# First full version of the fused patch-tokenizer, attention and mixture-of-experts block, with hand-placed semaphores on all engines

A Trainium2 kernel in raw Bass, reviewed for correctness before it was run.

## The reference

~~~python
import numpy as np
import jax
import jax.numpy as jnp
def _softmax(x, axis=-1):
    return jax.nn.softmax(x, axis=axis)
def _gelu(x):
    return jax.nn.gelu(x, approximate=True)
def _silu(x):
    return jax.nn.silu(x)
def _sigmoid(x):
    return jax.nn.sigmoid(x)
def _layernorm(x, axis=-1, eps=1e-05):
    m = jnp.mean(x, axis=axis, keepdims=True)
    v = jnp.var(x, axis=axis, keepdims=True)
    return (x - m) / jnp.sqrt(v + eps)
def _scatter_add(tgt, idx, src, axis=0):
    return tgt.at[idx].add(src)
def _segment_sum(src, seg, n):
    return jax.ops.segment_sum(src, seg, n)
kernel_name = 'mk_vit_tower_postln_d1_tok_img512_r4_b3beee'
def setup_inputs(seed: int=0):
    np.random.seed(seed)
    _w = jnp.asarray
    def _rec_inputs():
        import jax
        import jax.numpy as jnp
        _rk = jax.random.key(seed)
        x = 7.57192e-06 + 1.00007 * jax.random.normal(jax.random.fold_in(_rk, 1), (128, 64, 64, 3), jnp.float32)
        return x
    x = _rec_inputs()
    def _L0_tok_setup():
        import jax, jax.numpy as jnp
        import numpy as np
        B, H, W, C = (64, 224, 224, 3)
        P, D = (16, 128)
        LN_EPS = 0.001
        def _shift4(x):
            pad = lambda a, spec: jnp.pad(a, spec)
            right = pad(x[:, :, :-1, :], ((0, 0), (0, 0), (1, 0), (0, 0)))
            left = pad(x[:, :, 1:, :], ((0, 0), (0, 0), (0, 1), (0, 0)))
            down = pad(x[:, :-1, :, :], ((0, 0), (1, 0), (0, 0), (0, 0)))
            up = pad(x[:, 1:, :, :], ((0, 0), (0, 1), (0, 0), (0, 0)))
            return [right, left, down, up]
        key = jax.random.key(seed)
        k0, k1, k2 = jax.random.split(key, 3)
        x = jax.random.normal(k0, (B, H, W, C), jnp.float32)
        conv_w = jax.random.normal(k1, (P, P, 5 * C, D), jnp.float32) * 0.02
        conv_b = jnp.zeros((D,), jnp.float32)
        gamma = jnp.ones((D,), jnp.float32)
        beta = jnp.zeros((D,), jnp.float32)
        dense_w = jax.random.normal(k2, (D, D), jnp.float32) * 0.02
        dense_b = jnp.zeros((D,), jnp.float32)
        return {'x': x, 'conv_w': conv_w, 'conv_b': conv_b, 'gamma': gamma, 'beta': beta, 'dense_w': dense_w, 'dense_b': dense_b}
    _L0_tok_all = _L0_tok_setup()
    _L0_tok_in = {k: v for k, v in _L0_tok_all.items() if k in ('conv_w', 'conv_b', 'gamma', 'beta', 'dense_w', 'dense_b')}
    del _L0_tok_all
    def _L0_attn_setup():
        import jax, jax.numpy as jnp
        import numpy as np
        B, L, D, H = (2, 1024, 128, 8)
        DK = D // H
        SCALE = 1.0 / float(np.sqrt(DK))
        key = jax.random.key(seed)
        k1, k2, k3 = jax.random.split(key, 3)
        x = jax.random.normal(k1, (B, L, D), dtype=jnp.float32)
        w_qkv = jax.random.normal(k2, (3 * D, D), dtype=jnp.float32) * 0.02
        w_o = jax.random.normal(k3, (D, D), dtype=jnp.float32) * 0.02
        return {'x': x, 'w_qkv': w_qkv, 'w_o': w_o}
    _L0_attn_all = _L0_attn_setup()
    _L0_attn_in = {k: v for k, v in _L0_attn_all.items() if k in ('w_qkv', 'w_o')}
    del _L0_attn_all
    def _L0_ffn_setup():
        import jax, jax.numpy as jnp
        import numpy as np
        G = 4
        EPG = 4
        E = 16
        KG = 2
        K = 2
        GTP = 0.9
        TP = 0.9
        SCALE = 1.0 / float(np.sqrt(G))
        def _routing_weights(xf, Wr, br, Wgate, bgate):
            N = xf.shape[0]
            gp = jax.nn.softmax(xf @ Wr + br, axis=-1)
            order = jnp.argsort(-gp, axis=-1)
            sp_k = jnp.take_along_axis(gp, order, axis=-1)[:, :KG]
            idx_k = order[:, :KG]
            act = jnp.cumsum(sp_k, axis=-1) <= GTP
            act = act.at[:, 0].set(True)
            mp = sp_k * act
            rn = mp / (jnp.sum(mp, axis=-1, keepdims=True) + 1e-09)
            w_group = jnp.zeros((N, G), xf.dtype).at[jnp.arange(N)[:, None], idx_k].set(rn)
            ep = jax.nn.softmax(jnp.einsum('nd,gde->nge', xf, Wgate) + bgate, axis=-1)
            eorder = jnp.argsort(-ep, axis=-1)
            esp = jnp.take_along_axis(ep, eorder, axis=-1)[:, :, :K]
            eidx = eorder[:, :, :K]
            eact = jnp.cumsum(esp, axis=-1) <= TP
            eact = eact.at[:, :, 0].set(True)
            emp = esp * eact
            ern = emp / (jnp.sum(emp, axis=-1, keepdims=True) + 1e-09)
            w_exp = jnp.zeros((N, G, EPG), xf.dtype).at[jnp.arange(N)[:, None, None], jnp.arange(G)[None, :, None], eidx].set(ern)
            return (w_group[:, :, None] * w_exp * SCALE).reshape(N, E)
        key = jax.random.key(seed)
        ks = jax.random.split(key, 6)
        B, T, D, H = (2, 256, 128, 512)
        x = jax.random.normal(ks[0], (B, T, D), jnp.float32)
        Wr = jax.random.normal(ks[1], (D, G), jnp.float32) * 0.02
        br = jnp.zeros((G,), jnp.float32)
        Wgate = jax.random.normal(ks[2], (G, D, EPG), jnp.float32) * 0.02
        bgate = jnp.zeros((G, EPG), jnp.float32)
        W1 = jax.random.normal(ks[3], (E, D, H), jnp.float32) * 0.02
        W3 = jax.random.normal(ks[4], (E, D, H), jnp.float32) * 0.02
        W2 = jax.random.normal(ks[5], (E, H, D), jnp.float32) * 0.02
        return {'x': x, 'Wr': Wr, 'br': br, 'Wgate': Wgate, 'bgate': bgate, 'W1': W1, 'W3': W3, 'W2': W2}
    _L0_ffn_all = _L0_ffn_setup()
    _L0_ffn_in = {k: v for k, v in _L0_ffn_all.items() if k in ('Wr', 'br', 'Wgate', 'bgate', 'W1', 'W3', 'W2')}
    del _L0_ffn_all
    return {'x': x, 'L0_tok_conv_w': _L0_tok_in['conv_w'], 'L0_tok_conv_b': _L0_tok_in['conv_b'], 'L0_tok_gamma': _L0_tok_in['gamma'], 'L0_tok_beta': _L0_tok_in['beta'], 'L0_tok_dense_w': _L0_tok_in['dense_w'], 'L0_tok_dense_b': _L0_tok_in['dense_b'], 'L0_attn_w_qkv': _L0_attn_in['w_qkv'], 'L0_attn_w_o': _L0_attn_in['w_o'], 'L0_ffn_Wr': _L0_ffn_in['Wr'], 'L0_ffn_br': _L0_ffn_in['br'], 'L0_ffn_Wgate': _L0_ffn_in['Wgate'], 'L0_ffn_bgate': _L0_ffn_in['bgate'], 'L0_ffn_W1': _L0_ffn_in['W1'], 'L0_ffn_W3': _L0_ffn_in['W3'], 'L0_ffn_W2': _L0_ffn_in['W2']}
def reference(x, L0_tok_conv_w, L0_tok_conv_b, L0_tok_gamma, L0_tok_beta, L0_tok_dense_w, L0_tok_dense_b, L0_attn_w_qkv, L0_attn_w_o, L0_ffn_Wr, L0_ffn_br, L0_ffn_Wgate, L0_ffn_bgate, L0_ffn_W1, L0_ffn_W3, L0_ffn_W2):
    import jax
    import jax.numpy as jnp
    def _L0_tok_ref(x, conv_w, conv_b, gamma, beta, dense_w, dense_b):
        import jax, jax.numpy as jnp
        import numpy as np
        B, H, W, C = (64, 224, 224, 3)
        P, D = (16, 128)
        LN_EPS = 0.001
        def _shift4(x):
            pad = lambda a, spec: jnp.pad(a, spec)
            right = pad(x[:, :, :-1, :], ((0, 0), (0, 0), (1, 0), (0, 0)))
            left = pad(x[:, :, 1:, :], ((0, 0), (0, 0), (0, 1), (0, 0)))
            down = pad(x[:, :-1, :, :], ((0, 0), (1, 0), (0, 0), (0, 0)))
            up = pad(x[:, 1:, :, :], ((0, 0), (0, 1), (0, 0), (0, 0)))
            return [right, left, down, up]
        xs = jnp.concatenate([x, *_shift4(x)], axis=-1)
        y = jax.lax.conv_general_dilated(xs, conv_w, window_strides=(P, P), padding='VALID', dimension_numbers=('NHWC', 'HWIO', 'NHWC')) + conv_b
        y = y.reshape(y.shape[0], -1, D)
        mu = jnp.mean(y, axis=-1, keepdims=True)
        var = jnp.mean(jnp.square(y - mu), axis=-1, keepdims=True)
        y = (y - mu) * jax.lax.rsqrt(var + LN_EPS) * gamma + beta
        return y @ dense_w + dense_b
    def _L0_attn_ref(x, w_qkv, w_o):
        import jax, jax.numpy as jnp
        import numpy as np
        B, L, D, H = (2, 1024, 128, 8)
        DK = D // H
        SCALE = 1.0 / float(np.sqrt(DK))
        b, l, d = x.shape
        qkv = (x @ w_qkv.T).reshape(b, l, 3, H, DK).transpose(2, 0, 3, 1, 4)
        q, k, v = (qkv[0], qkv[1], qkv[2])
        scores = jnp.einsum('bhld,bhmd->bhlm', q, k) * SCALE
        attn = jax.nn.softmax(scores, axis=-1)
        ctx = jnp.einsum('bhlm,bhmd->bhld', attn, v)
        ctx = ctx.transpose(0, 2, 1, 3).reshape(b, l, d)
        return ctx @ w_o.T
    def _L0_ffn_ref(x, Wr, br, Wgate, bgate, W1, W3, W2):
        import jax, jax.numpy as jnp
        import numpy as np
        G = 4
        EPG = 4
        E = 16
        KG = 2
        K = 2
        GTP = 0.9
        TP = 0.9
        SCALE = 1.0 / float(np.sqrt(G))
        def _routing_weights(xf, Wr, br, Wgate, bgate):
            N = xf.shape[0]
            gp = jax.nn.softmax(xf @ Wr + br, axis=-1)
            order = jnp.argsort(-gp, axis=-1)
            sp_k = jnp.take_along_axis(gp, order, axis=-1)[:, :KG]
            idx_k = order[:, :KG]
            act = jnp.cumsum(sp_k, axis=-1) <= GTP
            act = act.at[:, 0].set(True)
            mp = sp_k * act
            rn = mp / (jnp.sum(mp, axis=-1, keepdims=True) + 1e-09)
            w_group = jnp.zeros((N, G), xf.dtype).at[jnp.arange(N)[:, None], idx_k].set(rn)
            ep = jax.nn.softmax(jnp.einsum('nd,gde->nge', xf, Wgate) + bgate, axis=-1)
            eorder = jnp.argsort(-ep, axis=-1)
            esp = jnp.take_along_axis(ep, eorder, axis=-1)[:, :, :K]
            eidx = eorder[:, :, :K]
            eact = jnp.cumsum(esp, axis=-1) <= TP
            eact = eact.at[:, :, 0].set(True)
            emp = esp * eact
            ern = emp / (jnp.sum(emp, axis=-1, keepdims=True) + 1e-09)
            w_exp = jnp.zeros((N, G, EPG), xf.dtype).at[jnp.arange(N)[:, None, None], jnp.arange(G)[None, :, None], eidx].set(ern)
            return (w_group[:, :, None] * w_exp * SCALE).reshape(N, E)
        B, T, D = x.shape
        xf = x.reshape(-1, D)
        tw = _routing_weights(xf, Wr, br, Wgate, bgate)
        out = jnp.zeros_like(xf)
        for e in range(E):
            h = jax.nn.silu(xf @ W1[e]) * (xf @ W3[e])
            out = out + tw[:, e:e + 1] * (h @ W2[e])
        return out.reshape(B, T, D)
    h = _L0_tok_ref(x, L0_tok_conv_w, L0_tok_conv_b, L0_tok_gamma, L0_tok_beta, L0_tok_dense_w, L0_tok_dense_b)
    h = _layernorm(h + _L0_attn_ref(h, L0_attn_w_qkv, L0_attn_w_o), axis=-1)
    h = _layernorm(h + _L0_ffn_ref(h, L0_ffn_Wr, L0_ffn_br, L0_ffn_Wgate, L0_ffn_bgate, L0_ffn_W1, L0_ffn_W3, L0_ffn_W2), axis=-1)
    return h
_drawn_inputs = setup_inputs
def setup_inputs(seed=0):
    import zlib
    import numpy as np
    out = dict(_drawn_inputs(seed))
    spreads = {'L0_tok_conv_b': (0.0, 0.1),
     'L0_tok_gamma': (1.0, 0.2),
     'L0_tok_beta': (0.0, 0.1),
     'L0_tok_dense_b': (0.0, 0.1),
     'L0_ffn_br': (0.0, 0.8),
     'L0_ffn_bgate': (0.0, 0.8)}
    factors = {'L0_attn_w_qkv': 2.738,
     'L0_ffn_Wr': 8.0,
     'L0_ffn_Wgate': 8.0,
     'L0_ffn_W1': 8.0,
     'L0_ffn_W3': 8.0,
     'L0_ffn_W2': 8.0}
    for name, (base, spread) in spreads.items():
        noise = np.random.default_rng([zlib.crc32(name.encode()), seed]).standard_normal(out[name].shape)
        drawn = base * np.exp(spread * noise) if base else spread * noise
        out[name] = jnp.asarray(drawn.astype(out[name].dtype))
    for name, factor in factors.items():
        out[name] = (out[name] * factor).astype(out[name].dtype)
    return out
~~~

## The kernel

A first version; none has passed the check yet.

The kernel runs the whole tower in one program. It performs a shifted-patch convolution as eight K-chunks, token layer norm and dense projection, 16-token attention through block-diagonal K and V, two-level top-2 routing, and a dense sweep over 16 experts with a final layer norm. Tokens are processed in four quarters of 512 in patch-major order, and PSUM's eight banks are shared between stages under explicit semaphores. The expert phase uses hardware loops with register-valued waits and double-buffered weights. The host only rearranges inputs and places the filter taps; arithmetic on the taps is done on the chip.

~~~python
from contextlib import ExitStack
import concourse.bass as bass
from concourse import mybir
ALU = mybir.AluOpType
ACT = mybir.ActivationFunctionType
AX = mybir.AxisListType
F32 = mybir.dt.float32
P = 128
D = 128
TOKENS = 2048
QT = 512
NQ = TOKENS // QT
TPQ = QT // P
IMG = 16
IPQ = QT // IMG
HEADS = 8
DK = D // HEADS
SCALE = DK ** -0.5
G = 4
EPG = 4
E = G * EPG
GR = G + 1
HID = 512
HC = HID // P
TILES = TOKENS // P
CH = 8
RIM = 96
TOK_EPS = 1e-3
LN_EPS = 1e-5
def build_program(nc, xmain, xrim, taps, wrim, conv_b, gamma, beta, dense_w, dense_b, wqkv_t,
                  wo_t, wroute, broute, w1, w3, w2, out):
    ctx = ExitStack()
    with ctx:
        def sb(name, shape):
            return ctx.enter_context(nc.sbuf_tensor(name, shape, F32))
        def sem(name):
            return ctx.enter_context(nc.semaphore(name))
        bank = [ctx.enter_context(nc.psum_tensor(f"bank{i}", [P, 512], F32)) for i in range(8)]
        CONV, TOKM, NORM, H0T, QB, KB, VB, ST = bank
        VT = [NORM, H0T]
        SC, PT, CTX, ATT = QB, KB, VB, TOKM
        X1T, LG = QB, KB
        ident = sb("ident", [P, P])
        tapsum = sb("tapsum", [P, 5, 6, D])
        wconv = sb("wconv", [P, CH, D])
        convb = sb("convb", [P, 1])
        gam = sb("gam", [P, 1])
        bet = sb("bet", [P, 1])
        dw = sb("dw", [P, D])
        dbcol = sb("dbcol", [P, 1])
        dbrow = sb("dbrow", [P, D])
        wqkv = sb("wqkv", [P, 3 * D])
        wo = sb("wo", [P, D])
        wr = sb("wr", [P, GR * 4])
        br = sb("br", [P, GR * 4])
        mhalf = sb("mhalf", [P, TPQ])
        tril = sb("tril", [P, 4, 4])
        xcol = sb("xcol", [P, 2, CH, QT])
        ycT = sb("ycT", [P, QT])
        st6 = sb("st6", [P, TPQ, 6])
        mv = sb("mv", [P, TPQ, 2])
        rstd = sb("rstd", [P, TPQ])
        st6b = sb("st6b", [P, TPQ, 6])
        mvb = sb("mvb", [P, TPQ, 2])
        rstdb = sb("rstdb", [P, TPQ])
        veps = sb("veps", [P, TPQ])
        vepsb = sb("vepsb", [P, TPQ])
        yn = sb("yn", [P, TPQ, D])
        yT = sb("yT", [P, QT])
        h0 = sb("h0", [P, TPQ, D])
        h0T = sb("h0T", [P, QT])
        qT = sb("qT", [P, QT])
        kT = sb("kT", [P, QT])
        vT = sb("vT", [P, QT])
        kblk = sb("kblk", [P, HEADS, QT])
        vblkT = sb("vblkT", [P, HEADS, QT])
        vblk = sb("vblk", [P, IPQ, D])
        sT = sb("sT", [P, QT])
        sc = sb("sc", [P, TPQ * HEADS, IMG])
        pe_ = sb("probs", [P, TPQ * HEADS, IMG])
        pn = sb("pn", [P, TPQ * HEADS, IMG])
        smax = sb("smax", [P, TPQ * HEADS])
        ssum = sb("ssum", [P, TPQ * HEADS])
        srec = sb("srec", [P, TPQ * HEADS])
        pT = sb("pT", [P, QT])
        ctxT = sb("ctxT", [P, QT])
        res = sb("res", [P, TPQ, D])
        x1 = sb("x1", [P, TILES, D])
        x1T = sb("x1T", [P, TILES * P])
        R = TPQ * GR
        lg = sb("lg", [P, R, 4])
        lmax = sb("lmax", [P, R])
        lsh = sb("lsh", [P, R, 4])
        lex = sb("lex", [P, R, 4])
        lsum = sb("lsum", [P, R])
        lrec = sb("lrec", [P, R])
        gp = sb("gp", [P, R, 4])
        gt = sb("gt", [P, R, 4, 4])
        eq = sb("eq", [P, R, 4, 4])
        eqt = sb("eqt", [P, R, 4, 4])
        gte = sb("gte", [P, R, 4, 4])
        rank = sb("rank", [P, R, 4])
        first = sb("first", [P, R, 4])
        second = sb("second", [P, R, 4])
        psec = sb("psec", [P, R, 4])
        p1 = sb("p1", [P, R])
        p2 = sb("p2", [P, R])
        cum = sb("cum", [P, R])
        keep2 = sb("keep2", [P, R])
        kept = sb("kept", [P, R, 4])
        mask = sb("mask", [P, R, 4])
        mp = sb("mp", [P, R, 4])
        msum = sb("msum", [P, R])
        mrec = sb("mrec", [P, R])
        wn = sb("wn", [P, R, 4])
        tw = sb("tw", [P, TILES, G, EPG])
        w1s = sb("w1s", [P, 2, HID])
        w3s = sb("w3s", [P, 2, HID])
        w2s = sb("w2s", [P, 2, HC, D])
        act = sb("act_", [P, 2, HID])
        gu = sb("gu", [P, 2, HC, P])
        guT = sb("guT", [P, 2, HC, P])
        acc = sb("acc", [P, TILES, D])
        dma_w = sem("dma_w")
        dma_c = sem("dma_c")
        x_in = [sem("x_in0"), sem("x_in1")]
        zeros = sem("zeros")
        ident_ok = sem("ident_ok")
        pool_c = sem("pool_c")
        wconv_ok = sem("wconv_ok")
        conv_ok = sem("conv_ok")
        yct_ok = sem("yct_ok")
        ytok_ok = sem("ytok_ok")
        var_ok = sem("var_ok")
        rstd_ok = sem("rstd_ok")
        yn_ok = sem("yn_ok")
        ynt_ok = sem("ynt_ok")
        yt_ok = sem("yt_ok")
        h0_ps = sem("h0_ps")
        h0t_ps = sem("h0t_ps")
        h0_ok = sem("h0_ok")
        h0t_ok = sem("h0t_ok")
        q_ps = sem("q_ps")
        k_ps = sem("k_ps")
        v_ps = sem("v_ps")
        q_ok = sem("q_ok")
        k_ok = sem("k_ok")
        v_ok = sem("v_ok")
        kblk_in = sem("kblk_in")
        vblk_in = sem("vblk_in")
        vt_ps = sem("vt_ps")
        vt_act = sem("vt_act")
        vt_dve = sem("vt_dve")
        st_ps = sem("st_ps")
        st_ok = sem("st_ok")
        sc_ps = sem("sc_ps")
        sh_ok = sem("sh_ok")
        exp_ok = sem("exp_ok")
        pn_ok = sem("pn_ok")
        pt_ps = sem("pt_ps")
        pt_ok = sem("pt_ok")
        ctx_ps = sem("ctx_ps")
        ctx_ok = sem("ctx_ok")
        att_ps = sem("att_ps")
        x1_ok = sem("x1_ok")
        x1t_ps = sem("x1t_ps")
        x1t_ok = sem("x1t_ok")
        lg_ps = sem("lg_ps")
        lsh_ok = sem("lsh_ok")
        lex_ok = sem("lex_ok")
        pool_s = sem("pool_s")
        dve_s = sem("dve_s")
        w_in = [sem("w_in0"), sem("w_in1")]
        up_ps = sem("up_ps")
        act_ok = sem("act_ok")
        gu_ok = sem("gu_ok")
        gut_ps = sem("gut_ps")
        gut_ok = sem("gut_ok")
        y_ps = sem("y_ps")
        acc_ok = sem("acc_ok")
        fin_ok = sem("fin_ok")
        out_done = sem("out_done")
        NSTEPS = E * TILES
        N_CONST = 12
        block = ctx.enter_context(nc.Block())
        @block.sync
        def _(sp):
            sp.dma_start(tapsum[:, :, :, :], taps).then_inc(dma_w, 16)
            sp.dma_start(wconv[0:RIM, 6:8, :], wrim).then_inc(dma_w, 16)
            def load_x(q, slot):
                sp.dma_start(xcol[:, slot, 0:6, :], xmain[q]).then_inc(x_in[slot], 16)
                sp.dma_start(xcol[0:RIM, slot, 6:8, :], xrim[q]).then_inc(x_in[slot], 16)
            load_x(0, 0)
            load_x(1, 1)
            def blocks(q):
                sp.wait_ge(zeros, 2)
                sp.wait_ge(k_ok, q + 1)
                sp.wait_ge(st_ps, q)
                for h in range(HEADS):
                    sp.dma_start(kblk[DK * h:DK * (h + 1), h, :],
                                 kT[DK * h:DK * (h + 1), :]).then_inc(kblk_in, 16)
                sp.wait_ge(v_ok, q + 1)
                sp.wait_ge(vt_ps, 8 * q)
                for h in range(HEADS):
                    sp.dma_start(vblkT[DK * h:DK * (h + 1), h, :],
                                 vT[DK * h:DK * (h + 1), :]).then_inc(vblk_in, 16)
            for q in range(NQ):
                if q + 2 < NQ:
                    sp.wait_ge(conv_ok, q + 1)
                    load_x(q + 2, q % 2)
                blocks(q)
            for e in range(E):
                if e >= 2:
                    sp.wait_ge(y_ps, (e - 1) * TILES)
                s = e % 2
                sp.dma_start(w1s[:, s, :], w1[e]).then_inc(w_in[s], 16)
                sp.dma_start(w3s[:, s, :], w3[e]).then_inc(w_in[s], 16)
                sp.dma_start(w2s[:, s, :, :], w2[e]).then_inc(w_in[s], 16)
            sp.wait_ge(fin_ok, TILES)
            sp.dma_start(out, acc[:, :, :]).then_inc(out_done, 16)
            sp.wait_ge(out_done, 16)
        @block.gpsimd
        def _(pool):
            pool.memset(ident[:, :], 0.0).then_inc(pool_c, 1)
            pool.wait_ge(pool_c, 1)
            pool.affine_select(out=ident[:, :], in_=ident[:, :], compare_op=ALU.not_equal, fill=1.0,
                               base=0, pattern=[[-1, P]], channel_multiplier=1).then_inc(ident_ok, 1)
            pool.memset(mhalf[:, :], -0.5).then_inc(pool_c, 1)
            pool.memset(tril[:, :, :], 1.0).then_inc(pool_c, 1)
            pool.wait_ge(pool_c, 3)
            pool.affine_select(out=tril[:, :, :], in_=tril[:, :, :], compare_op=ALU.is_gt, fill=0.0,
                               base=0, pattern=[[1, 4], [-1, 4]], channel_multiplier=0).then_inc(ident_ok, 1)
            pool.memset(kblk[:, :, :], 0.0).then_inc(zeros, 1)
            pool.memset(vblkT[:, :, :], 0.0).then_inc(zeros, 1)
            steps = [0]
            def rsqrt(dst, tmp, var, eps):
                pool.tensor_scalar(tmp, var, eps, None, ALU.add).then_inc(pool_s, 1)
                steps[0] += 1
                pool.wait_ge(pool_s, steps[0])
                pool.tensor_tensor(dst, tmp, mhalf[:, :], ALU.pow).then_inc(rstd_ok, 1)
            for q in range(NQ):
                pool.wait_ge(var_ok, 2 * q + 1)
                rsqrt(rstd[:, :], veps[:, :], mv[:, :, 1], TOK_EPS)
                pool.wait_ge(var_ok, 2 * q + 2)
                rsqrt(rstdb[:, :], vepsb[:, :], mvb[:, :, 1], LN_EPS)
            for t in range(NQ):
                pool.wait_ge(var_ok, 2 * NQ + t + 1)
                rsqrt(rstdb[:, :], vepsb[:, :], mvb[:, :, 1], LN_EPS)
        @block.scalar
        def _(ac):
            for dst, src in ((convb[:, :], conv_b), (gam[:, :], gamma), (bet[:, :], beta),
                             (dbcol[:, :], dense_b)):
                ac.dma_start(dst, src.rearrange("(p a) -> p a", a=1)).then_inc(dma_c, 16)
            for dst, src in ((dw, dense_w), (wqkv, wqkv_t), (wo, wo_t), (wr, wroute)):
                ac.dma_start(dst[:, :], src).then_inc(dma_c, 16)
            ac.dma_start(dbrow[:, :], dense_b.partition_broadcast(P)).then_inc(dma_c, 16)
            ac.dma_start(br[:, :], broute.partition_broadcast(P)).then_inc(dma_c, 16)
            ac.wait_ge(dma_c, 160)
            def conv_out(q):
                ac.wait_ge(conv_ok, q + 1)
                if q:
                    ac.wait_ge(ytok_ok, q)
                ac.activation(ycT[:, :], CONV[:, :], ACT.Identity, bias=convb[:, 0:1]).then_inc(yct_ok, 1)
            conv_out(0)
            for q in range(NQ):
                ac.wait_ge(ynt_ok, q + 1)
                ac.activation(yT[:, :], NORM[:, :], ACT.Identity, bias=bet[:, 0:1],
                              scale=gam[:, 0:1]).then_inc(yt_ok, 1)
                ac.wait_ge(h0t_ps, q + 1)
                ac.activation(h0T[:, :], H0T[:, :], ACT.Identity, bias=dbcol[:, 0:1]).then_inc(h0t_ok, 1)
                ac.wait_ge(q_ps, q + 1)
                ac.activation(qT[:, :], QB[:, :], ACT.Copy, scale=SCALE).then_inc(q_ok, 1)
                ac.wait_ge(k_ps, q + 1)
                if q:
                    ac.wait_ge(kblk_in, 128 * q)
                ac.activation(kT[:, :], KB[:, :], ACT.Copy).then_inc(k_ok, 1)
                ac.wait_ge(v_ps, q + 1)
                if q:
                    ac.wait_ge(vblk_in, 128 * q)
                ac.activation(vT[:, :], VB[:, :], ACT.Copy).then_inc(v_ok, 1)
                if q + 1 < NQ:
                    conv_out(q + 1)
                ac.wait_ge(st_ps, q + 1)
                ac.activation(sT[:, :], ST[:, :], ACT.Copy).then_inc(st_ok, 1)
                for j in range(4):
                    ac.wait_ge(vt_ps, 8 * q + 2 * j + 1)
                    if q and j == 0:
                        ac.wait_ge(ctx_ps, q)
                    ac.activation(vblk[:, 8 * j:8 * j + 4, :], VT[0][:, :].rearrange("p (i d) -> p i d", d=D),
                                  ACT.Copy).then_inc(vt_act, 1)
                    if j == 1:
                        ac.wait_ge(sh_ok, q + 1)
                        ac.activation(pe_[:, :, :], sc[:, :, :], ACT.Exp).then_inc(exp_ok, 1)
                ac.wait_ge(pt_ps, q + 1)
                ac.activation(pT[:, :], PT[:, :], ACT.Copy).then_inc(pt_ok, 1)
                ac.wait_ge(ctx_ps, q + 1)
                ac.activation(ctxT[:, :].rearrange("p (m i) -> p m i", i=IPQ),
                              CTX[:, :].rearrange("p (i m) -> p m i", i=IPQ), ACT.Copy).then_inc(ctx_ok, 1)
                ac.wait_ge(x1t_ps, q + 1)
                ac.activation(x1T[:, q * QT:(q + 1) * QT], X1T[:, :], ACT.Copy).then_inc(x1t_ok, 1)
                ac.wait_ge(lsh_ok, q + 1)
                ac.activation(lex[:, :, :], lsh[:, :, :], ACT.Exp).then_inc(lex_ok, 1)
            def silu_of(n, s):
                ac.wait_ge(up_ps, n + 1)
                ac.activation(act[:, s, :], bank[2 * s][:, :], ACT.Silu).then_inc(act_ok, 1)
            def gut_of(n, s):
                ac.wait_ge(gut_ps, n + 1)
                ac.activation(guT[:, s, :, :], bank[4 + s][:, :].rearrange("p (c t) -> p c t", t=P),
                              ACT.Copy).then_inc(gut_ok, 1)
            with ac.Fori(0, NSTEPS // 2) as k:
                for s in range(2):
                    silu_of(k * 2 + s, s)
                    gut_of(k * 2 + s, s)
        @block.vector
        def _(dve):
            N_Q = 0
            c = [0]
            def step(inst):
                inst.then_inc(dve_s, 1)
                c[0] += 1
            def settled():
                dve.wait_ge(dve_s, c[0])
            dve.wait_ge(dma_w, 32)
            tp = [tapsum[:, i, :, :] for i in range(5)]
            step(nc.vector.tensor_tensor(wconv[:, 0:6, :], tp[0], tp[1], ALU.add))
            step(nc.vector.tensor_tensor(tp[2], tp[2], tp[3], ALU.add))
            settled()
            step(nc.vector.tensor_tensor(wconv[:, 0:6, :], wconv[:, 0:6, :], tp[4], ALU.add))
            settled()
            nc.vector.tensor_tensor(wconv[:, 0:6, :], wconv[:, 0:6, :], tp[2], ALU.add).then_inc(wconv_ok, 1)
            dve.wait_ge(dma_c, 160)
            dve.wait_ge(ident_ok, 2)
            def stats(src, st, m):
                for t in range(TPQ):
                    step(nc.vector.bn_stats(st[:, t, :], src(t)))
                settled()
                for t in range(TPQ):
                    last = nc.vector.bn_aggr(m[:, t, :], st[:, t, :])
                    if t < TPQ - 1:
                        step(last)
                last.then_inc(var_ok, 1)
            for q in range(NQ):
                dve.wait_ge(ytok_ok, q + 1)
                stats(lambda t: TOKM[:, t * P:(t + 1) * P], st6, mv)
                dve.wait_ge(rstd_ok, 2 * q + 1)
                for t in range(TPQ):
                    last = nc.vector.tensor_scalar(yn[:, t, :], TOKM[:, t * P:(t + 1) * P], mv[:, t, 0:1],
                                                   rstd[:, t:t + 1], ALU.subtract, ALU.mult)
                last.then_inc(yn_ok, 1)
                dve.wait_ge(h0_ps, q + 1)
                nc.vector.tensor_tensor(h0[:, :, :], TOKM[:, :].rearrange("p (t d) -> p t d", d=D),
                                        dbrow[:, :].unsqueeze(1).to_broadcast([P, TPQ, D]),
                                        ALU.add).then_inc(h0_ok, 1)
                dve.wait_ge(sc_ps, q + 1)
                s3 = SC[:, :].rearrange("p (a m) -> p a m", m=IMG)
                step(nc.vector.tensor_reduce(smax[:, :], s3, AX.X, ALU.max))
                settled()
                nc.vector.tensor_tensor(sc[:, :, :], s3,
                                        smax[:, :].unsqueeze(2).to_broadcast([P, TPQ * HEADS, IMG]),
                                        ALU.subtract).then_inc(sh_ok, 1)
                for j in range(4):
                    dve.wait_ge(vt_ps, 8 * q + 2 * j + 2)
                    if q and j == 0:
                        dve.wait_ge(ctx_ps, q)
                    nc.vector.tensor_copy(vblk[:, 8 * j + 4:8 * j + 8, :],
                                          VT[1][:, :].rearrange("p (i d) -> p i d", d=D)).then_inc(vt_dve, 1)
                    if j == 1:
                        dve.wait_ge(exp_ok, q + 1)
                        step(nc.vector.tensor_reduce(ssum[:, :], pe_[:, :, :], AX.X, ALU.add))
                        settled()
                        step(nc.vector.reciprocal(srec[:, :], ssum[:, :]))
                        settled()
                        nc.vector.tensor_tensor(pn[:, :, :], pe_[:, :, :],
                                                srec[:, :].unsqueeze(2).to_broadcast([P, TPQ * HEADS, IMG]),
                                                ALU.mult).then_inc(pn_ok, 1)
                dve.wait_ge(att_ps, q + 1)
                step(nc.vector.tensor_tensor(res[:, :, :], ATT[:, :].rearrange("p (t d) -> p t d", d=D),
                                             h0[:, :, :], ALU.add))
                settled()
                stats(lambda t: res[:, t, :], st6b, mvb)
                dve.wait_ge(rstd_ok, 2 * q + 2)
                for t in range(TPQ):
                    last = nc.vector.tensor_scalar(x1[:, q * TPQ + t, :], res[:, t, :], mvb[:, t, 0:1],
                                                   rstdb[:, t:t + 1], ALU.subtract, ALU.mult)
                last.then_inc(x1_ok, 1)
                dve.wait_ge(lg_ps, q + 1)
                lv = LG[:, 0:TPQ * GR * 4].rearrange("p (t c) -> p t c", c=GR * 4)
                step(nc.vector.tensor_tensor(lg[:, :, :].rearrange("p (t g) e -> p t (g e)", g=GR), lv,
                                             br[:, :].unsqueeze(1).to_broadcast([P, TPQ, GR * 4]), ALU.add))
                settled()
                step(nc.vector.tensor_reduce(lmax[:, :], lg[:, :, :], AX.X, ALU.max))
                settled()
                b4 = lambda a: a[:, :].unsqueeze(2).to_broadcast([P, R, 4])
                nc.vector.tensor_tensor(lsh[:, :, :], lg[:, :, :], b4(lmax), ALU.subtract).then_inc(lsh_ok, 1)
                dve.wait_ge(lex_ok, q + 1)
                step(nc.vector.tensor_reduce(lsum[:, :], lex[:, :, :], AX.X, ALU.add))
                settled()
                step(nc.vector.reciprocal(lrec[:, :], lsum[:, :]))
                settled()
                step(nc.vector.tensor_tensor(gp[:, :, :], lex[:, :, :], b4(lrec), ALU.mult))
                settled()
                other = gp[:, :, :].unsqueeze(2).to_broadcast([P, R, 4, 4])
                own = gp[:, :, :].unsqueeze(3).to_broadcast([P, R, 4, 4])
                trilb = tril[:, :, :].rearrange("p i j -> p (i j)").unsqueeze(1).to_broadcast([P, R, 16])
                f2 = lambda a: a[:, :, :, :].rearrange("p r i j -> p r (i j)")
                step(nc.vector.tensor_tensor(gt[:, :, :, :], other, own, ALU.is_gt))
                step(nc.vector.tensor_tensor(eq[:, :, :, :], other, own, ALU.is_equal))
                step(nc.vector.tensor_reduce(p1[:, :], gp[:, :, :], AX.X, ALU.max))
                settled()
                step(nc.vector.tensor_tensor(f2(eqt), f2(eq), trilb, ALU.mult))
                settled()
                step(nc.vector.tensor_tensor(f2(gte), f2(gt), f2(eqt), ALU.add))
                settled()
                step(nc.vector.tensor_reduce(rank[:, :, :], gte[:, :, :, :], AX.X, ALU.add))
                settled()
                step(nc.vector.tensor_scalar(first[:, :, :], rank[:, :, :], 0.0, None, ALU.is_equal))
                step(nc.vector.tensor_scalar(second[:, :, :], rank[:, :, :], 1.0, None, ALU.is_equal))
                settled()
                step(nc.vector.tensor_tensor(psec[:, :, :], gp[:, :, :], second[:, :, :], ALU.mult))
                settled()
                step(nc.vector.tensor_reduce(p2[:, :], psec[:, :, :], AX.X, ALU.add))
                settled()
                step(nc.vector.tensor_tensor(cum[:, :], p1[:, :], p2[:, :], ALU.add))
                settled()
                step(nc.vector.tensor_scalar(keep2[:, :], cum[:, :], 0.9, None, ALU.is_le))
                settled()
                step(nc.vector.tensor_tensor(kept[:, :, :], second[:, :, :], b4(keep2), ALU.mult))
                settled()
                step(nc.vector.tensor_tensor(mask[:, :, :], first[:, :, :], kept[:, :, :], ALU.add))
                settled()
                step(nc.vector.tensor_tensor(mp[:, :, :], gp[:, :, :], mask[:, :, :], ALU.mult))
                settled()
                step(nc.vector.tensor_reduce(msum[:, :], mp[:, :, :], AX.X, ALU.add))
                settled()
                step(nc.vector.tensor_scalar(msum[:, :], msum[:, :], 1e-9, None, ALU.add))
                settled()
                step(nc.vector.reciprocal(mrec[:, :], msum[:, :]))
                settled()
                step(nc.vector.tensor_tensor(wn[:, :, :], mp[:, :, :], b4(mrec), ALU.mult))
                settled()
                wv = wn[:, :, :].rearrange("p (t g) e -> p t g e", g=GR)
                for t in range(TPQ):
                    step(nc.vector.scalar_tensor_tensor(
                        out=tw[:, q * TPQ + t, :, :], in0=wv[:, t, 0, :].unsqueeze(2).to_broadcast([P, G, EPG]),
                        scalar=float(G ** -0.5), in1=wv[:, t, 1:GR, :], op0=ALU.mult, op1=ALU.mult))
            step(nc.vector.tensor_copy(acc[:, :, :], x1[:, :, :]))
            settled()
            def gated(n, s):
                dve.wait_ge(act_ok, n + 1)
                nc.vector.tensor_tensor(gu[:, s, :, :].rearrange("p c t -> p (c t)"), act[:, s, :],
                                        bank[2 * s + 1][:, :], ALU.mult).then_inc(gu_ok, 1)
            with dve.Fori(0, E) as e:
                for t in range(TILES):
                    n = e * TILES + t
                    gated(n, t % 2)
                    dve.wait_ge(y_ps, n + 1)
                    dve.wait_ge(acc_ok, n)
                    nc.vector.scalar_tensor_tensor(
                        out=acc[:, t, :], in0=bank[6 + t % 2][:, 0:D],
                        scalar=tw[:, t, :, :].rearrange("p g e -> p (g e)")[:, bass.ds(e, 1)],
                        in1=acc[:, t, :], op0=ALU.mult, op1=ALU.add).then_inc(acc_ok, 1)
            dve.wait_ge(acc_ok, NSTEPS)
            for qq in range(NQ):
                stats(lambda t: acc[:, qq * TPQ + t, :], st6b, mvb)
                dve.wait_ge(rstd_ok, 2 * NQ + qq + 1)
                for t in range(TPQ):
                    i = qq * TPQ + t
                    nc.vector.tensor_scalar(acc[:, i, :], acc[:, i, :], mvb[:, t, 0:1],
                                            rstdb[:, t:t + 1], ALU.subtract, ALU.mult).then_inc(fin_ok, 1)
                dve.wait_ge(fin_ok, (qq + 1) * TPQ)
        @block.tensor
        def _(pe):
            T = nc.tensor
            pe.wait_ge(wconv_ok, 1)
            pe.wait_ge(ident_ok, 1)
            pe.wait_ge(dma_c, 160)
            def conv(q):
                s = q % 2
                pe.wait_ge(x_in[s], 32 * (q // 2 + 1))
                if q:
                    pe.wait_ge(yct_ok, q)
                for ch in range(CH):
                    k = P if ch < 6 else RIM
                    last = T.matmul(CONV[:, :], wconv[0:k, ch, :], xcol[0:k, s, ch, :],
                                    start=(ch == 0), stop=(ch == CH - 1))
                last.then_inc(conv_ok, 1)
            def transposes(dst, src):
                for t in range(TPQ):
                    last = T.transpose(dst[:, t * P:(t + 1) * P], src(t), ident[:, :])
                return last
            tile = lambda a: (lambda t: a[:, t * P:(t + 1) * P])
            heads3 = lambda a: (lambda t: a[:, t * HEADS:(t + 1) * HEADS, :].rearrange("p h m -> p (h m)"))
            of_image = lambda a, i: a[:, :, :].rearrange("p h t -> p (h t)")[:, i:HEADS * QT:IPQ]
            conv(0)
            for q in range(NQ):
                pe.wait_ge(yct_ok, q + 1)
                if q:
                    pe.wait_ge(x1_ok, q)
                transposes(TOKM, tile(ycT)).then_inc(ytok_ok, 1)
                pe.wait_ge(yn_ok, q + 1)
                if q:
                    pe.wait_ge(vt_act, 4 * q)
                    pe.wait_ge(vt_dve, 4 * q)
                transposes(NORM, lambda t: yn[:, t, :]).then_inc(ynt_ok, 1)
                pe.wait_ge(yt_ok, q + 1)
                T.matmul(H0T[:, :], dw[:, :], yT[:, :], start=True, stop=True).then_inc(h0t_ps, 1)
                for t in range(TPQ):
                    last = T.matmul(TOKM[:, t * P:(t + 1) * P], yT[:, t * P:(t + 1) * P], dw[:, :],
                                    start=True, stop=True)
                last.then_inc(h0_ps, 1)
                pe.wait_ge(h0t_ok, q + 1)
                if q:
                    pe.wait_ge(x1t_ok, q)
                    pe.wait_ge(lsh_ok, q)
                for i, (dst, done) in enumerate(((KB, k_ps), (VB, v_ps), (QB, q_ps))):
                    j = (1, 2, 0)[i]
                    T.matmul(dst[:, :], wqkv[:, j * D:(j + 1) * D], h0T[:, :], start=True,
                             stop=True).then_inc(done, 1)
                if q + 1 < NQ:
                    conv(q + 1)
                pe.wait_ge(kblk_in, 128 * (q + 1))
                pe.wait_ge(q_ok, q + 1)
                if q:
                    pe.wait_ge(st_ok, q)
                for i in range(IPQ):
                    last = T.matmul(ST[:, i * IMG:(i + 1) * IMG], of_image(kblk, i),
                                    qT[:, i:QT:IPQ], start=True, stop=True)
                last.then_inc(st_ps, 1)
                def value_fill(f):
                    if f >= 2:
                        pe.wait_ge((vt_act, vt_dve)[f % 2], 4 * q + f // 2)
                    for i in range(4 * f, 4 * f + 4):
                        last = T.transpose(VT[f % 2][:, (i % 4) * D:(i % 4 + 1) * D],
                                           of_image(vblkT, i), ident[:, :])
                    last.then_inc(vt_ps, 1)
                pe.wait_ge(vblk_in, 128 * (q + 1))
                value_fill(0)
                value_fill(1)
                pe.wait_ge(st_ok, q + 1)
                transposes(SC, tile(sT)).then_inc(sc_ps, 1)
                for f in range(2, 8):
                    value_fill(f)
                pe.wait_ge(pn_ok, q + 1)
                pe.wait_ge(k_ok, q + 1)
                transposes(PT, heads3(pn)).then_inc(pt_ps, 1)
                pe.wait_ge(pt_ok, q + 1)
                pe.wait_ge(v_ok, q + 1)
                pe.wait_ge(vt_act, 4 * q + 4)
                pe.wait_ge(vt_dve, 4 * q + 4)
                for i in range(IPQ):
                    last = T.matmul(CTX[:, i * IMG:(i + 1) * IMG], vblk[:, i, :],
                                    pT[:, i * IMG:(i + 1) * IMG], start=True, stop=True)
                last.then_inc(ctx_ps, 1)
                pe.wait_ge(ctx_ok, q + 1)
                pe.wait_ge(h0_ok, q + 1)
                for t in range(TPQ):
                    last = T.matmul(ATT[:, t * P:(t + 1) * P], ctxT[:, t * P:(t + 1) * P], wo[:, :],
                                    start=True, stop=True)
                last.then_inc(att_ps, 1)
                pe.wait_ge(x1_ok, q + 1)
                transposes(X1T, lambda t: x1[:, q * TPQ + t, :]).then_inc(x1t_ps, 1)
                pe.wait_ge(x1t_ok, q + 1)
                for t in range(TPQ):
                    i = q * TPQ + t
                    last = T.matmul(LG[:, t * GR * 4:(t + 1) * GR * 4], x1T[:, i * P:(i + 1) * P], wr[:, :],
                                    start=True, stop=True)
                last.then_inc(lg_ps, 1)
            pe.wait_ge(lsh_ok, NQ)
            with pe.Fori(0, E // 2) as e2:
                for half in range(2):
                    pe.wait_ge(w_in[half], e2 * 48 + 48)
                    for t in range(TILES):
                        n = e2 * (2 * TILES) + half * TILES + t
                        s = t % 2
                        up, gate = bank[2 * s], bank[2 * s + 1]
                        lhs = x1T[:, t * P:(t + 1) * P]
                        if not (half == 0 and t < 2):
                            pe.wait_ge(gu_ok, n - 1)
                        else:
                            pe.wait_ge(gu_ok, e2 * (2 * TILES) if t == 0 else e2 * (2 * TILES))
                        T.matmul(up[:, :], lhs, w1s[:, half, :], start=True, stop=True)
                        T.matmul(gate[:, :], lhs, w3s[:, half, :], start=True, stop=True).then_inc(up_ps, 1)
                        pe.wait_ge(gu_ok, n + 1)
                        for c4 in range(HC):
                            last = T.transpose(bank[4 + s][:, c4 * P:(c4 + 1) * P], gu[:, s, c4, :], ident[:, :])
                        last.then_inc(gut_ps, 1)
                        pe.wait_ge(gut_ok, n + 1)
                        if half or t >= 2:
                            pe.wait_ge(acc_ok, n - 1)
                        else:
                            pe.wait_ge(acc_ok, e2 * (2 * TILES))
                        for c4 in range(HC):
                            last = T.matmul(bank[6 + s][:, 0:D], guT[:, s, c4, :], w2s[:, half, c4, :],
                                            start=(c4 == 0), stop=(c4 == HC - 1))
                        last.then_inc(y_ps, 1)
def host_layout(x, conv_w):
    import numpy as np
    x = np.asarray(x)
    w = np.asarray(conv_w)
    B = x.shape[0]
    S = 16
    xp = np.zeros((B, 66, 66, 3), x.dtype)
    xp[:, 1:65, 1:65] = x
    main = x.reshape(NQ, IPQ, 4, S, 4, S, 3).transpose(3, 5, 6, 0, 2, 4, 1).reshape(6, P, NQ, QT)
    main = np.ascontiguousarray(main.transpose(2, 1, 0, 3))
    cols = np.stack([xp[:, 1:65, 0:64:S], xp[:, 1:65, 17:66:S]])
    cols = cols.reshape(2, NQ, IPQ, 4, S, 4, 3).transpose(0, 4, 6, 1, 3, 5, 2).reshape(RIM, NQ, QT)
    rows = np.stack([xp[:, 0:64:S, 1:65], xp[:, 17:66:S, 1:65]])
    rows = rows.reshape(2, NQ, IPQ, 4, 4, S, 3).transpose(0, 5, 6, 1, 3, 4, 2).reshape(RIM, NQ, QT)
    rim = np.ascontiguousarray(np.stack([cols, rows]).transpose(2, 1, 0, 3))
    c, r, l, d, u = (w[:, :, 3 * i:3 * i + 3] for i in range(5))
    t = np.zeros((5, S, S, 3, D), w.dtype)
    t[0] = c
    t[1][:, :-1] = r[:, 1:]
    t[2][:, 1:] = l[:, :-1]
    t[3][:-1] = d[1:]
    t[4][1:] = u[:-1]
    taps = np.ascontiguousarray(t.reshape(5, 6, P, D).transpose(2, 0, 1, 3))
    wrim = np.stack([np.stack([r[:, 0], l[:, S - 1]]).reshape(RIM, D),
                     np.stack([d[0], u[S - 1]]).reshape(RIM, D)])
    return main, rim, taps, np.ascontiguousarray(wrim.transpose(1, 0, 2))
def kernel(**inputs):
    import numpy as np
    import concourse.bacc as bacc
    from concourse.bass_utils import run_bass_kernel_spmd
    g = {k: np.asarray(v) for k, v in inputs.items()}
    main, rim, taps, wrim = host_layout(g["x"], g["L0_tok_conv_w"])
    wroute = np.concatenate([g["L0_ffn_Wr"], g["L0_ffn_Wgate"].transpose(1, 0, 2).reshape(D, 16)], axis=1)
    broute = np.concatenate([g["L0_ffn_br"], g["L0_ffn_bgate"].reshape(16)])
    arrays = {
        "xmain": main, "xrim": rim, "taps": taps, "wrim": wrim,
        "conv_b": g["L0_tok_conv_b"], "gamma": g["L0_tok_gamma"], "beta": g["L0_tok_beta"],
        "dense_w": g["L0_tok_dense_w"], "dense_b": g["L0_tok_dense_b"],
        "wqkv_t": g["L0_attn_w_qkv"].T, "wo_t": g["L0_attn_w_o"].T,
        "wroute": wroute, "broute": broute,
        "w1": g["L0_ffn_W1"], "w3": g["L0_ffn_W3"],
        "w2": g["L0_ffn_W2"].reshape(E, HC, P, D).transpose(0, 2, 1, 3),
    }
    arrays = {k: np.ascontiguousarray(v) for k, v in arrays.items()}
    nc = bacc.Bacc("TRN2", target_bir_lowering=False, num_devices=1)
    args = [nc.dram_tensor(f"in_{k}", v.shape, mybir.dt.from_np(v.dtype), kind="ExternalInput").ap()
            for k, v in arrays.items()]
    out = nc.dram_tensor("out", (P, TILES, D), F32, kind="ExternalOutput").ap()
    build_program(nc, *args, out)
    r = run_bass_kernel_spmd(nc, [{f"in_{k}": v for k, v in arrays.items()}], core_ids=[0])
    got = r.results[0]["out"]
    got = got.transpose(1, 0, 2).reshape(NQ, IMG, IPQ, D).transpose(0, 2, 1, 3)
    return np.ascontiguousarray(got).reshape(NQ * IPQ, IMG, D)
~~~

## The check

The check is the build for the chip, then a run in the instruction-level simulator with its race detector on. The run must end, and the outputs must be finite and agree with the reference within bounds. The ways it can end:

A. it passes
B. a data race: two accesses to the same memory (SBUF, PSUM or DRAM) that nothing orders, a PSUM bank conflict among them
C. a semaphore race: a wait that different increments can meet, or an increment or clear that is not ordered with a wait and can change what the wait sees
D. deadlock or hang: instructions wait on each other for ever, whether the build finds the cycle, the simulator stops, or the run times out
E. NaN or inf turns up in an output or on the way
F. wrong values: finite, but they differ from the reference by more than the check allows
G. a read of memory that was never written or still holds another tile's data, or an access out of bounds
H. the build refuses the kernel: no space, an operand or instruction that the hardware rules do not allow, or a check of the builder such as low-precision accumulation
I. the chip stops the program with an error

## The review, before the run

**Layout.** `host_layout` places the shifted taps correctly: `t[1][:, :-1] = r[:, 1:]` matches right[w] = x[w-1]. The missing edge column is x[16w-1], which is `xp[..., 0:64:S]`. The main input gives 768 rows = 6×128, and the rims use 96 rows in chunks 6 and 7. Those chunks are read only to `RIM`, so rows 96–127 are never touched. Columns are patch·32 + image, and the final host transpose undoes this.

**Attention.** `of_image` takes 128 elements at stride 32, which is (head, patch). After `SC`, each partition holds one (image, query) pair and the free axis is (tile, head, key). The `ctxT` copy changes image-major back to patch-major. `kblk` and `vblkT` are fully zeroed (`zeros` = 2) before the diagonal DMAs.

**PSUM reuse, bank by bank.**
- CONV: `conv(q)` waits `yct_ok >= q`.
- TOKM/ATT: the transposes wait `x1_ok >= q`; the dense matmuls follow `yn_ok`; ATT waits `h0_ok`.
- NORM and H0T as VT: fill f waits `4*q + f // 2`, and the next quarter waits `4*q` on both counters.
- QB/SC/X1T: ordered by `q_ok`, then `x1_ok`, then `x1t_ok`.
- KB/PT/LG: ordered by `k_ok`, `pt_ok`, `lsh_ok`.
- VB/CTX: ordered by `v_ok`, `ctx_ok`. ST: ordered by `st_ok`.
- Before the expert phase, `pe.wait_ge(lsh_ok, NQ)` closes bank 5, the last bank still open.

Many matmuls set `start=True` in one bank on disjoint columns. The Trainium skill's "PSUM — Partial Sum Buffer" says this clears bits and not data. The only accumulating groups, CONV and the expert output, run without interruption in their banks.

**SBUF reuse.** `kT` is rewritten after `kblk_in >= 128*q`. `kblk` is refilled after `st_ps >= q`, and `vblkT` after `vt_ps >= 8*q`. `vblk` is rewritten after `ctx_ps >= q`. `xcol` slot q%2 is reloaded after `conv_ok >= q+1`.

**Counts.**
- `dma_c`: 10 × 16 = 160. `dma_w`: 32.
- `x_in`: 32 per load. `w_in`: 48 per expert. `fin_ok`: 16.
- `var_ok` and `rstd_ok` advance by two per quarter, then one per final group, on both sides.
- Every `dve_s` increment passes through `step`, so `settled` waits for the true total.

**Same-engine reads after writes on VectorE.** Each dependent pair has `settled()` or a round trip through another engine. For example, `h0` is ordered by `h0_ok`, PE and `att_ps`; `acc` is ordered by `wait_ge(acc_ok, n)`.

**Expert loop.** At step n, PE waits `gu_ok >= n-1`, which frees both up/gate banks of parity s. At n = 32·e2 it waits for 32·e2, already reached by the previous step. The output bank waits `acc_ok >= n-1`. VectorE runs `gated(n)`, then acc(n). `gated(n)` needs acc(n-1), whose `y_ps` PE has already raised, and ScalarE's `act_ok >= n+1`, whose `up_ps` PE raises before it waits `gu_ok >= n+1`, so there is no cycle. Weight slot e%2 is refilled after `y_ps >= (e-1)*16`.

**Start-up and quarter order.** PE issues `conv(q+1)` before the `kblk_in` wait, and SP issues `load_x(q+2)` before `blocks(q)`. No cycle was found.

**Space and operands.** SBUF totals about 196.5 kB per partition against roughly 208 KiB usable (the Trainium skill, "SBUF — State Buffer"). PSUM is exactly eight banks. No VectorE instruction takes two PSUM tensors. The rank comparisons need three free dimensions, and the triangular mask is flattened.

**Numerics.** The two epsilons are right. Ties are broken by lower index as in the reference. `cum <= 0.9` is a hard threshold over 10,240 rows. With fp32 error near 1e-6, a flip is possible but unlikely.

**Least trust.** Builder acceptance deserves the least trust. The doubtful items are `ALU.pow` as a GpSimd `tensor_tensor`, the register-offset scalar `[:, bass.ds(e, 1)]`, waits on expressions such as `n - 1`, and the positional arguments of `tensor_reduce`. No line here proves them wrong.

Chances: A 60%, B 6%, C 3%, D 4%, E 2%, F 8%, G 2%, H 13%, I 2%.

Forecast: A

## The result

The version passed the check.

## Why

The pass agrees with the review's forecast. No earlier try and no run with a part left out is shown, so what follows on single lines is read from the code.

**Weight and input slots.** SP refills weight slot e % 2 after `sp.wait_ge(y_ps, (e - 1) * TILES)`. For e = 2 that is 16, so expert 0's last output matmul is done. A threshold of `(e - 2) * TILES` would be 0 there and would let the DMA overwrite weights still in use (not run). `xcol` is guarded alike by `sp.wait_ge(conv_ok, q + 1)` before `load_x(q + 2, q % 2)`. Each slot has its own semaphore, and its next load is gated on work that followed the full count. Later completions therefore cannot meet an earlier wait.

**Shared DMA counts.** Eight DMAs of 16 feed `kblk_in` each quarter. PE waits `128 * (q + 1)`, the whole total. A smaller count would not say which head had landed.

**V transposes.** Fills alternate between two banks, ScalarE draining even fills and VectorE odd ones. `pe.wait_ge((vt_act, vt_dve)[f % 2], 4 * q + f // 2)` asks at f = 2 for one ScalarE drain in this quarter. One less could let PE overwrite NORM before it is read (not run). The Exp and the probabilities sit inside j = 1 on both engines. The Exp needs `sh_ok`, which VectorE raises after `sc_ps` and before its first drain, and the probabilities need `exp_ok`. PE raises `sc_ps` before fill 2, so no cycle forms.

**VectorE chains.** `settled()` waits for `c[0]`, and `step` raises the count and attaches the increment together. In `stats` the last `bn_aggr` carries `var_ok` and skips `step`, so the total stays true. Counting it without a `dve_s` increment would have made the next `settled()` wait for ever (not run).

**Expert loop.** PE waits `gu_ok >= n + 1` inside each step, and VectorE issues acc(n-1) before gated(n). Step n-1 has thus already waited for `gu_ok >= n`, at least what the top of step n asks (`n - 1`, or `n` at the first tile of an even expert). If VectorE finishes in program order, the later `acc_ok` wait is met as well. The loop is close to serial, so the two-bank rotation is under little pressure.

**Start-up.** PE waits only `wconv_ok` for the filter, yet the rim chunks 6 and 7 come by DMA. VectorE's `dve.wait_ge(dma_w, 32)` precedes that increment and covers it.

**Unwritten bytes.** Chunks 6 and 7 fill 96 partitions, and `k = P if ch < 6 else RIM` limits both operands. Using P there would read memory never written, which the simulator fills with NaN.

**Numbers.** Taps and rims match the padded shifts, `tril` breaks ties toward the lower index, and the two epsilons are kept apart.

**Not settled.** Several waits seem to be implied by others: `ac.wait_ge(kblk_in, 128 * q)` follows from `k_ps`, which PE raises after its own `kblk_in` wait. No run shows which are needed. The pass gives no distance from any error bound and does not show how close a row came to the 0.9 cutoff.

## On a chip

The simulator pass does not show chip timing or the chip's own rounding in the `pow` step. A small difference in `pow`, which comes before the routing decision, could flip a row at the 0.9 cutoff; this rests on the code and on nothing run here. Groups such as the four `bn_aggr` carry their cross-engine increment on the last instruction only: matmuls have been measured to complete in order and VectorE's queue is strict FIFO, but nothing shown measures VectorE's completion order in this use.

## The review in hindsight

The forecast was right. What decided it was going through PSUM bank by bank and finding an ordering wait for each reuse, then checking the semaphore totals and the order of work between engines for cycles. The builder items it trusted least, `ALU.pow` on GpSimd and `[:, bass.ds(e, 1)]`, were accepted, as the pass shows.

One statement was looser than the code. "Each dependent pair has `settled()` or a round trip through another engine" hides that, in `stats`, the round trip hangs on the fourth `bn_aggr` alone. The first three `mv` columns are covered only through VectorE's order, since no `settled()` stands between them and the `tensor_scalar` that reads them.

The expert-loop paragraph was right that `gu_ok >= n-1` frees the up and gate banks, but PE's `pe.wait_ge(gu_ok, n + 1)` two steps earlier had already waited for that same count. Neither point changes the outcome.

## What to carry to other kernels

In a hand-synchronised kernel, work out for each slot refill which step last read the slot, and put the first real trip into the threshold; an offset of one buffer turn is enough to overwrite live data. When several DMAs share a semaphore, wait for their whole total and gate the next batch on work that followed that wait. When one increment stands for a group of instructions, write down which engine order it relies on, because the Trainium skill's "VectorE: DVE Perf Modes" warns that VectorE order alone does not make a read after a write safe.
